# A change to a kernel

A Trainium2 kernel in Tile. Each change is traced through the code before it is run; then its result is given, and at the end why.

## The inputs

The reference program's inputs, by name, type and shape:

~~~text
L0_attn_x: float32 [4, 1024, 256]
L0_attn_wq: float32 [256, 256]
L0_attn_w_down: float32 [256, 128]
L0_attn_wk_up: float32 [128, 256]
L0_attn_wv_up: float32 [128, 256]
L0_attn_wo: float32 [256, 256]
L0_ffn_q_nw: float32 [255, 256]
L0_ffn_q_nb: float32 [255]
L0_ffn_q_w1: float32 [256, 256, 16]
L0_ffn_q_b1: float32 [256, 16]
L0_ffn_q_w2: float32 [256, 16, 256]
L0_ffn_q_b2: float32 [256, 256]
L0_ffn_k_nw: float32 [255, 256]
L0_ffn_k_nb: float32 [255]
L0_ffn_k_w1: float32 [256, 256, 16]
L0_ffn_k_b1: float32 [256, 16]
L0_ffn_k_w2: float32 [256, 16, 256]
L0_ffn_k_b2: float32 [256, 256]
L0_ffn_v_nw: float32 [255, 256]
L0_ffn_v_nb: float32 [255]
L0_ffn_v_w1: float32 [256, 256, 16]
L0_ffn_v_b1: float32 [256, 16]
L0_ffn_v_w2: float32 [256, 16, 256]
L0_ffn_v_b2: float32 [256, 256]
L0_ffn_f_nw: float32 [255, 256]
L0_ffn_f_nb: float32 [255]
L0_ffn_f_w1: float32 [256, 256, 16]
L0_ffn_f_b1: float32 [256, 16]
L0_ffn_f_w2: float32 [256, 16, 256]
L0_ffn_f_b2: float32 [256, 256]
~~~

## The kernel

This version passes the check below. Parts that the changes do not touch are left out, as marked.

~~~python
import math
from contextlib import ExitStack, contextmanager
from itertools import chain, islice
import numpy as np
import concourse.bacc as bacc
import concourse.bass as bass
import concourse.tile as tile
from concourse import mybir
from concourse._compat import with_exitstack
from concourse.bass_utils import run_bass_kernel_spmd
from concourse.bass_types import dram_disjoint_views
from concourse.masks import make_identity, make_upper_triangular
F32 = mybir.dt.float32
BF16 = mybir.dt.bfloat16
I32 = mybir.dt.int32
AF = mybir.ActivationFunctionType
ALU = mybir.AluOpType
AX = mybir.AxisListType
PSUM = bass.MemoryType.PSUM
DRAM = bass.MemoryType.DRAM
P = 128
B, T, E = 4, 1024, 256
NTOK = B * T
NT = NTOK // P
TPB = T // P
KC = E // P
DEPTH = 8
NODES = 2**DEPTH - 1
LEAVES = 2**DEPTH
LW = 16
EPB = P // LW
NBLK = LEAVES // EPB
BLK_LEVEL = 5
NGRP = (NTOK - NBLK) // P + NBLK
GCOL = 64
NSLOT = NGRP * P
FFFS = ("q", "k", "v", "f")
XW = E + 1
GT = 4
GTOK = GT * P
H = 16
HD = E // H
HPAD = 32
LAT = E // 2
PAGE = 64
NEG = -1.0e30
C_JC, C_G, C_B, C_N2, C_EID, C_PID = 0, 32, 96, 128, 256, 257
C_COLS = 258
def bc(ap, axis, n):
    v = ap.unsqueeze(axis)
    shape = list(v.shape)
    shape[axis] = n
    return v.to_broadcast(shape)
@with_exitstack
def macaron_kernel(ctx: ExitStack, tc: tile.TileContext, a: dict, out: bass.AP):
    nc = tc.nc
    const = ctx.enter_context(tc.tile_pool(name="const", bufs=1))
    resid = ctx.enter_context(tc.tile_pool(name="resid", bufs=1))
    dram = ctx.enter_context(tc.tile_pool(name="dram", bufs=1, space=DRAM))
    psum = {}
    @contextmanager
    def banks(pairs, singles, few=0):
        with ExitStack() as es:
            for key, bufs in (("two", pairs), ("big", singles), ("sm", few)):
                if bufs:
                    psum[key] = es.enter_context(
                        tc.tile_pool(name=f"p{key}", bufs=bufs, space=PSUM, reuse_waits="tile")
                    )
            if not few:
                psum["sm"] = psum["big"]
            yield
    n_psum = [0]
    def bank(key, shape):
        n_psum[0] += 1
        tag = "big" if psum[key] is psum["big"] else key
        return psum[key].tile(shape, F32, tag=tag, name=f"{key}{n_psum[0]}")
    def two(shape):
        return bank("two", shape)
    def big(shape):
        return bank("big", shape)
    def sm(shape):
        return bank("sm", shape)
    xres = resid.tile([P, NT, E], F32, name="xres")
    moments = [resid.tile([P, NT, 2], F32, name=f"moments{i}") for i in range(2)]
    xn = None
    ident = const.tile([P, P], F32, name="ident")
    make_identity(nc, ident)
    tri = const.tile([P, P], BF16, name="tri")
    make_upper_triangular(nc, tri, 1.0, diag=False)
    ones = const.tile([P, P], BF16, name="ones")
    nc.gpsimd.memset(ones, 1.0)
    cst = const.tile([P, C_COLS], F32, name="cst")
    nc.sync.dma_start(cst, a["cst"])
    pid = cst[:, C_PID : C_PID + 1]
    eid = const.tile([P, P], F32, name="eid")
    for e in range(EPB):
        nc.vector.memset(eid[:, e * LW : (e + 1) * LW], float(e))
    nwT = const.tile([P, KC, len(FFFS), 2 * P], F32, name="nwT")
    thr = const.tile([P, len(FFFS), 2], F32, name="thr")
    anc = const.tile([P, 2, LEAVES], BF16, name="anc")
    oneb = const.tile([P, 2], F32, name="oneb")
    leafs = const.tile([P, 2, NBLK + 2], BF16, name="leafs")
    mod32 = const.tile([P, 1], F32, name="mod32")
    with tc.tile_pool(name="nodes", bufs=2) as np_, banks(0, 8):
        nc.vector.memset(nwT[:, :, :, NODES:], 0.0)
        nc.vector.memset(thr, 0.0)
        for f, nm in enumerate(FFFS):
            pt = [sm([P, 2 * P]) for _ in range(KC)]
            for r in range(2):
                n = min(P, NODES - r * P)
                nw = np_.tile([P, E], F32, name="nw", bufs=8)
                nc.sync.dma_start(nw[:n], a[f"{nm}_nw"][r * P : r * P + n, :])
# ... lines 113 to 115 left out
                for c in range(KC):
                    nc.tensor.transpose(
                        pt[c][:, r * P : r * P + n], nw[:n, c * P : (c + 1) * P], ident[:n, :n]
                    )
            for c in range(KC):
                nc.vector.tensor_copy(nwT[:, c, f, :NODES], pt[c][:, :NODES])
        nc.vector.tensor_scalar_mul(thr, thr, -1.0)
        row = np_.tile([P, LEAVES], F32, name="row", bufs=1)
        nc.vector.tensor_scalar_mul(row[:, :P], cst[:, C_N2 : C_N2 + P], 0.5)
        nc.vector.tensor_scalar_add(row[:, P:], row[:, :P], float(P))
        num = np_.tile([P, 2], F32, name="num", bufs=1)
# ... lines 127 to 129 left out
        t1 = np_.tile([P, 1], F32, name="t1", bufs=1)
        for q in range(1, 4):
            nc.vector.tensor_scalar(t1, pid, 32.0 * q, -32.0, ALU.is_ge, ALU.mult)
            nc.vector.tensor_add(mod32, mod32, t1)
        nc.vector.tensor_add(mod32, mod32, pid)
        for r in range(2):
            wid = np_.tile([P, 1], F32, name="wid")
            lvl = np_.tile([P, 1], F32, name="lvl")
            nc.vector.memset(wid, float(LEAVES))
            nc.vector.memset(lvl, 1.0)
            for k in range(1, DEPTH + 1):
                for dst, step in ((wid, -(2.0 ** (DEPTH - k))), (lvl, 2.0 ** (k - 1))):
                    nc.vector.tensor_scalar(
                        t1, num[:, r : r + 1], 2.0**k - 1.0, step, ALU.is_ge, ALU.mult
                    )
                    nc.vector.tensor_add(dst, dst, t1)
            lo = np_.tile([P, 1], F32, name="lo")
# ... lines 147 to 149 left out
            part = np_.tile([P, LEAVES], F32, name="part")
            sign = np_.tile([P, LEAVES], F32, name="sign")
# ... lines 152 to 158 left out
        keep = np_.tile([P, 1], F32, name="keep", bufs=1)
        nc.vector.tensor_scalar(keep, pid, float(P - 1), None, ALU.is_lt)
        nc.vector.tensor_scalar(anc[:, 1, :], anc[:, 1, :], keep, None, ALU.mult)
        for r in range(2):
# ... lines 163 to 170 left out
            by = np_.tile([P, NBLK + 1], F32, name="by")
# ... lines 172 to 176 left out
            blk = np_.tile([P, 1], F32, name="blk")
# ... lines 178 to 181 left out
    for nm in FFFS[:3]:
        xs.append(dram.tile([NSLOT, XW], F32, name=f"xs_{nm}"))
        osrt.append(dram.tile([NSLOT, E], F32, name=f"os_{nm}"))
    xs.append(xs[0])
    osrt.append(osrt[0])
    zero = const.tile([P, XW], F32, name="zero")
    nc.vector.memset(zero, 0.0)
    def rows_moments(pool, dst, src):
        st = pool.tile([P, 6], F32, name="bn_st", tag="bn_st")
        nc.vector.bn_stats(st, src)
        nc.vector.bn_aggr(dst, st)
    def both_norms(pool, var, n):
        r = pool.tile([P, n], F32, name="ln_r", tag="ln_r")
# ... lines 195 to 197 left out
        s = pool.tile([P, n], F32, name="sd_r", tag="sd_r")
# ... lines 199 to 205 left out
    def transposed(pool, src, nm, bufs=None):
        pt = sm([P, KC, P])
        for c in range(KC):
            nc.tensor.transpose(pt[:, c, :], src[:, c * P : (c + 1) * P], ident)
        dst = pool.tile([P, KC, P], F32, name=nm, tag=nm, bufs=bufs)
        nc.scalar.copy(dst, pt)
        return dst
    def x_of(t):
        return xn[:, t, 1 : 1 + E]
    def row_of(f, t):
        lo = 1 - f % 2
        return xn[:, t, lo : lo + XW]
    def leaf_col(f):
        return 0 if f % 2 else E + 1
    def route(pool, f, t, oh, acc, leaf):
        xT = pool.tile([P, KC, GTOK], F32, name="xT", tag="xT")
# ... lines 222 to 230 left out
        bits = pool.tile([P, 2, GTOK], BF16, name="bits", tag="bits")
# ... lines 232 to 243 left out
        hot = pool.tile([P, 2, GTOK], BF16, name="hot", tag="hot")
# ... lines 245 to 271 left out
        nc.vector.tensor_copy(xn[:, t : t + GT, lc : lc + 1], pr[:, :, NBLK + 1 :])
    def routes(pool, f, oh, acc, leaf, before):
        n = NT // GT
        live = {}
        before(0)
        for k in range(n + 3):
            for j in (k - 1, k - 3, k, k - 2):
                if 0 <= j < n:
                    if j == k:
                        live[k] = route(pool, f, k * GT, oh, acc, leaf)
                    next(live[j], None)
            if k + 1 < n:
                before(k + 1)
    def place(pool, oh, acc, slot, gblk, sel):
        pc = sm([P, NBLK])
        nc.tensor.matmul(pc, ones, acc[:, NT], start=True, stop=True)
        cnt = pool.tile([P, NBLK], F32, name="cnt", tag="cnt")
        nc.vector.tensor_copy(cnt, pc)
        m1 = pool.tile([P, NBLK, NT], BF16, name="m1", tag="m1")
# ... lines 291 to 293 left out
        ng = pool.tile([P, NBLK], F32, name="ng", tag="ng")
        nc.vector.tensor_reduce(ng, m1, AX.X, ALU.add)
        gend = pool.tile([P, NBLK], F32, name="gend", tag="gend")
        onesf = cst[:, C_B + 1 : C_B + 2].to_broadcast([P, NBLK])
        nc.vector.tensor_tensor_scan(gend, onesf, ng, 0.0, ALU.mult, ALU.add)
        first = pool.tile([P, NBLK], F32, name="first", tag="first")
        nc.vector.tensor_sub(first, gend, ng)
        nc.vector.tensor_scalar_mul(first, first, float(P))
        for h in range(2):
# ... lines 303 to 306 left out
            row = pool.tile([P, NT // 2, NBLK], F32, name="row", tag="row")
            nc.vector.tensor_tensor(row, pr, bc(first, 1, NT // 2), ALU.add)
            nc.vector.tensor_tensor(row, row, oh[:, ts_, :], ALU.mult)
            sf = pool.tile([P, NT // 2], F32, name="sf", tag="sf", bufs=2)
            nc.vector.tensor_reduce(sf, row, AX.X, ALU.add)
            nc.vector.tensor_copy(slot[h], sf)
        gb = pool.tile([P, GCOL], F32, name="gb", tag="gb")
        for h in range(2):
            gs = slice(h * GCOL // 2, (h + 1) * GCOL // 2)
            m2 = pool.tile([P, GCOL // 2, NBLK], BF16, name="m2", tag="m1")
# ... lines 317 to 323 left out
    def slot_of(slot, t):
        h, i = divmod(t, NT // 2)
        return slot[h][:, i : i + 1]
    def scatter(f, slot):
        views = dram_disjoint_views(xs[f], NT)
        for t in range(NT):
            nc.gpsimd.indirect_dma_start(
                out=views[t],
                out_offset=bass.IndirectOffsetOnAxis(ap=slot_of(slot, t), axis=0),
                in_=row_of(f, t),
                in_offset=None,
            )
    def load_second(pool, f):
        w2 = pool.tile([P, NBLK, E], F32, name=f"w2_{FFFS[f]}", tag="w2")
        nc.sync.dma_start(w2, a[f"{FFFS[f]}_w2"].rearrange("(b e) l d -> (e l) b d", e=EPB))
        return w2
    def load_first(pool, f, w1, b1p):
        nm = FFFS[f]
        b1 = pool.tile([3 * NBLK, P], F32, name=f"b1_{nm}", tag="b1")
# ... lines 343 to 355 left out
        def load(hf, c):
            raw = pool.tile([P, P, LW], F32, name=f"raw_{nm}{hf}{c}", tag="raw", bufs=2)
            nc.sync.dma_start(raw, a[f"{nm}_w1"][hf * P : (hf + 1) * P, c * P : (c + 1) * P])
            return raw
# ... lines 360 to 378 left out
    PRE = 4
    REGS = 16
    def leaves(pool, f, w1, w2, b1p, sel, gblk, func):
        x0, lf = (1, 0) if f % 2 else (0, E)
        blk = {}
        def load(g):
            xg = pool.tile([P, XW], F32, name="xg", tag="xg", bufs=PRE + 2)
            nc.sync.dma_start(xg, xs[f][g * P : (g + 1) * P, :])
            return xg
        def turn(xg):
            pa = sm([P, KC, P])
            for c in range(KC):
                nc.tensor.transpose(pa[:, c, :], xg[:, x0 + c * P : x0 + (c + 1) * P], ident)
            xT = pool.tile([P, KC, P], F32, name="xgT", tag="xgT", bufs=3)
            nc.vector.tensor_copy(xT, pa)
            return xT
        def hidden(g, xg, xT):
# ... lines 396 to 413 left out
            hm = pool.tile([P, P], F32, name="hm", tag="hm", bufs=3)
# ... lines 415 to 418 left out
        def active(hm):
            pt = sm([P, P])
            nc.tensor.transpose(pt, hm, ident)
            hid = pool.tile([P, P], F32, name="hid", tag="hid", bufs=3)
            nc.scalar.activation(hid, pt, func)
            return hid
        def result(g, hid):
            po = sm([P, E])
            nc.tensor.matmul(po, hid, w2[:, bass.ds(blk.pop(g), 1), :], start=True, stop=True)
            og = pool.tile([P, E], F32, name="og", tag="og", bufs=4)
            nc.scalar.copy(og, po)
            nc.sync.dma_start(osrt[f][g * P : (g + 1) * P, :], og)
# ... lines 431 to 444 left out
    def fetch(pool, f, t, slot, bufs=3):
        y = pool.tile([P, E], F32, name=f"y_{FFFS[f]}", tag=f"y_{FFFS[f]}", bufs=bufs)
        nc.gpsimd.indirect_dma_start(
            out=y,
            out_offset=None,
            in_=osrt[f],
            in_offset=bass.IndirectOffsetOnAxis(ap=slot_of(slot, t), axis=0),
        )
        return y
    def fetch_b2(pool, f, t, leaf, bufs=3):
        b2 = pool.tile([P, E], F32, name=f"b2_{FFFS[f]}", tag=f"b2_{FFFS[f]}", bufs=bufs)
        nc.gpsimd.indirect_dma_start(
            out=b2,
            out_offset=None,
            in_=a[f"{FFFS[f]}_b2"],
            in_offset=bass.IndirectOffsetOnAxis(ap=leaf[:, t : t + 1], axis=0),
        )
        return b2
    def score(pool, qT, kT, i):
        ps = two([P, T])
        for n0 in range(0, T, 512):
# ... lines 466 to 473 left out
        mx = pool.tile([P, 1], F32, name="mx", tag="mx")
        nc.vector.tensor_reduce(mx, ps, AX.X, ALU.max)
        nc.vector.tensor_scalar_mul(mx, mx, -1.0 / math.sqrt(E))
        pr = pool.tile([P, T], F32, name="pr", tag="pr")
        rs = pool.tile([P, 1], F32, name="rs", tag="rs")
        nc.scalar.activation(pr, ps, AF.Exp, bias=mx, scale=1.0 / math.sqrt(E), accum_out=rs)
        nc.vector.reciprocal(rs, rs)
        return pr, rs
    def weigh(pool, vb, t, pr, rs):
        pT = pool.tile([P, TPB, P], F32, name="pT", tag="pT")
        hb = TPB // 2
        for h, copy in enumerate((nc.vector.tensor_copy, nc.scalar.copy)):
            pt = sm([P, hb, P])
            for j in range(hb):
                n0 = (h * hb + j) * P
                nc.tensor.transpose(pt[:, j, :], pr[:, n0 : n0 + P], ident)
            copy(pT[:, h * hb : (h + 1) * hb], pt)
        po = sm([P, E])
        for j in range(TPB):
            nc.tensor.matmul(po, pT[:, j, :], vb[:, j, :], start=(j == 0), stop=(j == TPB - 1))
        nc.vector.scalar_tensor_tensor(x_of(t), po, rs, x_of(t), ALU.mult, ALU.add)
    def ffn(first: bool, last: bool):
        nonlocal xn
        def drain(*gens):
            for g in gens:
                for _ in g:
                    pass
        def stage(es, name, bufs, side="left"):
            return es.enter_context(
                tc.tile_pool(name=name, bufs=bufs, side=side, reuse_waits="tile")
            )
        with ExitStack() as es:
            xn = stage(es, "xnp", 1).tile([P, NT, E + 2], F32, name="xn")
            idx = stage(es, "idx", 1)
            slot, leaf, gblk, sel, b1p = [], [], [], [], []
            for nm in FFFS:
                slot.append(
                    [idx.tile([P, NT // 2], I32, name=f"slot_{nm}{h}") for h in range(2)]
                )
                leaf.append(idx.tile([P, NT], I32, name=f"leaf_{nm}"))
                gblk.append(idx.tile([1, GCOL], I32, name=f"gblk_{nm}"))
                sel.append(idx.tile([3 * NBLK, GCOL], BF16, name=f"sel_{nm}"))
                b1p.append(idx.tile([3 * NBLK, P], BF16, name=f"b1p_{nm}"))
            def hots_of(pool, f, bufs):
                nm = FFFS[f]
                oh = pool.tile([P, NT, NBLK], BF16, name=f"oh_{nm}", tag="oh", bufs=bufs)
                acc = pool.tile([P, NT + 1, NBLK], BF16, name=f"acc_{nm}", tag="acc", bufs=bufs)
                nc.vector.memset(acc[:, 0], 0.0)
                return oh, acc
            qs = ExitStack()
            with ExitStack() as ws, banks(0, 8):
                wp, raw, lp = stage(ws, "w", 1), stage(ws, "raw", 1), stage(ws, "leaves", 2)
                def w1_of(f):
                    return wp.tile([P, KC, NBLK, P], F32, name=f"w1_{FFFS[f]}", tag="w1")
                with ExitStack() as hs:
                    hp, pp = stage(hs, "head", 2), stage(hs, "place", 1)
                    scale = None
                    if first:
                        mom = hp.tile([P, NT, 2], F32, name="mom", bufs=1)
# ... lines 533 to 570 left out
                    hot = hots_of(pp, 1, 2)
                    routes(hp, 1, *hot, leaf[1], lambda k: drain(islice(build, 3)))
                    drain(build)
                    place(pp, *hot, slot[1], gblk[1], sel[1])
                    scatter(1, slot[1])
                    drain(leaves(lp, 0, w1, w2, b1p[0], sel[0], gblk[0], AF.Relu))
                    w2 = load_second(wp, 1)
                    w1 = w1_of(1)
                    build = load_first(raw, 1, w1, b1p[1])
                    next(build)
                    hot = hots_of(pp, 2, 2)
                    routes(hp, 2, *hot, leaf[2], lambda k: drain(islice(build, 3)))
                    drain(build)
                    place(pp, *hot, slot[2], gblk[2], sel[2])
                    scatter(2, slot[2])
                    drain(leaves(lp, 1, w1, w2, b1p[1], sel[1], gblk[1], AF.Relu))
                w2 = load_second(wp, 2)
                w1 = w1_of(2)
                build = load_first(raw, 2, w1, b1p[2])
                hot_f = hots_of(stage(es, "hot_f", 1, "right"), 3, 1)
                head = stage(qs, "qk", 1, "right")
                early = stage(ws, "early", 2)
                qT0 = head.tile([P, KC, T], F32, name="qT0")
                kT0 = head.tile([P, KC, T], F32, name="kT0")
                def turned(pool, f, t, dst, bufs=3):
                    y, b2 = fetch(pool, f, t, slot[f], bufs), fetch_b2(pool, f, t, leaf[f], bufs)
                    yield
                    nc.vector.tensor_add(y, y, b2)
                    pt = sm([P, KC, P])
                    for c in range(KC):
                        nc.tensor.transpose(pt[:, c, :], y[:, c * P : (c + 1) * P], ident)
                    nc.scalar.copy(dst, pt)
                def first_batch():
                    for f, dst in ((1, kT0), (0, qT0)):
                        for i in range(TPB):
                            yield turned(early, f, i, dst[:, :, i * P : (i + 1) * P], 2)
                drain(build)
                coming, gen = [], first_batch()
                for k, _ in enumerate(leaves(lp, 2, w1, w2, b1p[2], sel[2], gblk[2], AF.Relu)):
                    if k % 3 == 0:
                        coming.append(next(gen, iter(())))
                        for g in coming[-2:]:
                            next(g, None)
                drain(*coming)
                for g in gen:
                    drain(g)
            with qs, ExitStack() as ats, banks(2, 4):
                ap = stage(ats, "attn", 2)
                ready = {}
                def values(b):
                    vb = ap.tile([P, TPB, E], F32, name="vb", tag="vb")
                    for i in range(TPB):
                        t = b * TPB + i
                        y, b2 = fetch(ap, 2, t, slot[2]), fetch_b2(ap, 2, t, leaf[2])
                        nc.vector.tensor_add(vb[:, i, :], y, b2)
                    return vb
                def gather(b):
                    qT = ap.tile([P, KC, T], F32, name="qT", tag="qT")
                    kT = ap.tile([P, KC, T], F32, name="kT", tag="kT")
                    vb = ap.tile([P, TPB, E], F32, name="vb", tag="vb")
                    ready[b] = qT, kT, vb
                    for i in range(TPB):
                        t = b * TPB + i
                        for f, dst in ((0, qT), (1, kT)):
                            drain(turned(ap, f, t, dst[:, :, i * P : (i + 1) * P]))
                        y, b2 = fetch(ap, 2, t, slot[2]), fetch_b2(ap, 2, t, leaf[2])
                        nc.vector.tensor_add(vb[:, i, :], y, b2)
                        yield
                ready[0] = qT0, kT0, values(0)
                late = None
                paths = []
                for b in range(B):
                    ahead = gather(b + 1) if b + 1 < B else iter(())
                    qT, kT, vb = ready.pop(b)
                    for i in range(TPB):
                        now = b * TPB + i, vb, *score(ap, qT, kT, i)
                        next(ahead, None)
                        if late:
                            t, v, *pr = late
                            weigh(ap, v, t, *pr)
                            for path in paths:
                                next(path, None)
                            if t % GT == GT - 1:
                                paths.append(route(ap, 3, t - GT + 1, *hot_f, leaf[3]))
                        late = now
                    drain(ahead)
                t, v, *pr = late
                weigh(ap, v, t, *pr)
                drain(*paths, route(ap, 3, t - GT + 1, *hot_f, leaf[3]))
            with ExitStack() as fs, banks(0, 8):
                wp, raw = stage(fs, "w_f", 1), stage(fs, "raw_f", 1)
                pp, lp, ep = stage(fs, "place_f", 1), stage(fs, "leaves_f", 2), stage(fs, "end", 2)
                w1 = wp.tile([P, KC, NBLK, P], F32, name="w1_f", tag="w1")
                build = load_first(raw, 3, w1, b1p[3])
                next(build)
                w2 = load_second(wp, 3)
                place(pp, *hot_f, slot[3], gblk[3], sel[3])
                scatter(3, slot[3])
                drain(build)
                def settle():
                    for t in range(NT):
                        b2 = fetch_b2(ep, 3, t, leaf[3], bufs=4)
                        yield
                        for add in (x_of(t), b2):
                            nc.vector.scalar_tensor_tensor(
                                xres[:, t, :], add, 0.5, xres[:, t, :], ALU.mult, ALU.add
                            )
                        yield
                settling = settle()
                for _ in leaves(lp, 3, w1, w2, b1p[3], sel[3], gblk[3], AF.Gelu):
                    next(settling, None)
                drain(settling)
                for t in range(NT):
                    y = fetch(ep, 3, t, slot[3], bufs=4)
                    nc.vector.scalar_tensor_tensor(
                        xres[:, t, :], y, 0.5, xres[:, t, :], ALU.mult, ALU.add
                    )
                    if last:
                        nc.sync.dma_start(
                            out[t // TPB, (t % TPB) * P : (t % TPB + 1) * P, :], xres[:, t, :]
                        )
                    else:
                        rows_moments(ep, moments[0][:, t, :], xres[:, t, :])
    def attention():
        QB = 4
        QN = QB * P
        MROW, PROW = HD, HD + 1
        with ExitStack() as es:
            es.enter_context(banks(0, 6, 2))
            wp = es.enter_context(tc.tile_pool(name="aw", bufs=1, reuse_waits="tile"))
            ap = es.enter_context(tc.tile_pool(name="mla", bufs=2, reuse_waits="tile"))
            wq = wp.tile([P, KC, E], F32, name="wq_sb")
            nc.sync.dma_start(wq, a["wq"].rearrange("(c p) n -> p c n", p=P))
            wd = wp.tile([P, KC, LAT], F32, name="wd_sb")
            nc.sync.dma_start(wd, a["w_down"].rearrange("(c p) n -> p c n", p=P))
            wkv = wp.tile([P, 2, E], F32, name="wkv_sb")
            nc.sync.dma_start(wkv[:, 0, :], a["wk_up"])
            nc.sync.dma_start(wkv[:, 1, :], a["wv_up"])
            wo = wp.tile([P, KC, E], F32, name="wo_sb")
            nc.sync.dma_start(wo, a["wo"].rearrange("(c p) n -> p c n", p=P))
            rope = wp.tile([P, TPB, 2, HD], F32, name="rope_sb")
            nc.sync.dma_start(rope, a["rope"])
            kpad = wp.tile([P, H, HPAD], F32, name="kpad")
            qpad = wp.tile([P, H, HPAD], F32, name="qpad")
            mpad = wp.tile([P, H, HPAD], F32, name="mpad")
            for pad in (kpad, qpad, mpad):
                nc.vector.memset(pad, 0.0)
            nc.vector.memset(kpad[:, :, MROW : MROW + 1], 1.0)
            qhide = wp.tile([P, TPB, TPB], F32, name="qhide")
            khide = wp.tile([P, TPB, TPB], F32, name="khide")
            for hide in (qhide, khide):
                nc.vector.memset(hide, 0.0)
            for i in range(TPB):
                nc.vector.memset(qhide[:PAGE, i, i : i + 1], NEG)
                nc.vector.memset(khide[PAGE:, i, i : i + 1], 1.0)
            vpads = []
            for n in range(2):
                v = wp.tile([P, TPB, H, HPAD], F32, name=f"vpad{n}")
                nc.gpsimd.memset(v, 0.0)
                nc.gpsimd.memset(v[:, :, :, HD : HD + 1], 1.0)
                vpads.append(v)
            def rotate(dst, src, i):
                s2 = src.rearrange("p h (w s) -> p h w s", s=2)
                tmp = ap.tile([P, H, HD], F32, name="rtmp", tag="rtmp", bufs=1)
                t2 = tmp.rearrange("p h (w s) -> p h w s", s=2)
                sn = rope[:, i, 1, :].rearrange("p (w s) -> p w s", s=2)
                nc.vector.tensor_tensor(dst[:, :, :HD], src, bc(rope[:, i, 0, :], 1, H), ALU.mult)
                for s in range(2):
                    nc.vector.tensor_tensor(
                        t2[:, :, :, s], s2[:, :, :, 1 - s], bc(sn[:, :, s], 1, H), ALU.mult
                    )
                nc.gpsimd.tensor_add(dst[:, :, :HD], dst[:, :, :HD], tmp)
                hide = qhide if dst is qpad else khide
                nc.gpsimd.tensor_copy(dst[:, :, PROW : PROW + TPB], bc(hide[:, i, :], 1, H))
            def heads_out(src):
                pt = sm([P, H // 4, P])
                for hg in range(H // 4):
                    nc.tensor.transpose(
                        pt[:, hg, :],
                        src[:, 4 * hg : 4 * hg + 4, :].rearrange("p h d -> p (h d)"),
                        ident,
                    )
                return pt
            mv = moments[0]
            rstd = wp.tile([P, NT], F32, name="rstd")
            nc.vector.tensor_scalar_add(rstd, mv[:, :, 1], 1e-5)
            nc.scalar.activation(rstd, rstd, AF.Sqrt)
            nc.vector.reciprocal(rstd, rstd)
            qTs, kTs = {}, {}
            def prepare(b, i):
                v, t = vpads[b % 2], b * TPB + i
                if i == 0:
                    qTs[b] = ap.tile([P, H // 4, T], F32, name="qTh", tag="qTh")
                    kTs[b] = ap.tile([P, H // 4, T], F32, name="kTh", tag="kTh")
                z = ap.tile([P, E], F32, name="z", tag="z")
                nc.vector.tensor_scalar(
                    z, xres[:, t, :], mv[:, t, 0:1], rstd[:, t : t + 1], ALU.subtract, ALU.mult
                )
                zT = transposed(ap, z, "zT")
                yield
                pl = sm([LAT, P])
                for c in range(KC):
                    nc.tensor.matmul(
                        pl, wd[:, c, :], zT[:, c, :], start=(c == 0), stop=(c == KC - 1)
                    )
                lat = ap.tile([LAT, P], F32, name="lat", tag="lat")
                nc.scalar.copy(lat, pl)
                yield
                pq = sm([P, H, HD])
                for c in range(KC):
                    nc.tensor.matmul(
                        pq, zT[:, c, :], wq[:, c, :], start=(c == 0), stop=(c == KC - 1)
                    )
                rotate(qpad, pq, i)
                yield
                pk = sm([P, 2, H, HD])
                nc.tensor.matmul(pk, lat, wkv, start=True, stop=True)
                rotate(kpad, pk[:, 0], i)
                nc.scalar.copy(v[:, i, :, :HD], pk[:, 1])
                yield
                nc.scalar.copy(qTs[b][:, :, i * P : (i + 1) * P], heads_out(qpad))
                yield
                nc.scalar.copy(kTs[b][:, :, i * P : (i + 1) * P], heads_out(kpad))
            mxs = {}
            def largest(b, i, hg, c, pair):
                qT, kT, w = qTs[b], kTs[b], (i + 1) * P
                if (b, i) not in mxs:
                    mxs[b, i] = ap.tile([P, 2, H], F32, name="mxh", tag="mxh")
                n0 = 512 * c
                n = min(512, w - n0)
                for u in range(2 * pair, 2 * pair + 2):
                    r, h = HPAD * u, 4 * hg + u
                    ps = big([P, 512])
                    nc.tensor.matmul(
                        ps[:, :n],
                        qT[r : r + HPAD, hg, i * P : (i + 1) * P],
                        kT[r : r + HPAD, hg, n0 : n0 + n],
                        start=True,
                        stop=True,
                    )
                    nc.vector.tensor_reduce(
                        mxs[b, i][:, c, h : h + 1], ps[:, :n], AX.X, ALU.max
                    )
            def guard(b, i):
                mx = mxs.pop((b, i))
                if i >= QB:
                    nc.vector.tensor_max(mx[:, 0], mx[:, 0], mx[:, 1])
                nc.gpsimd.tensor_scalar_mul(mpad[:, :, MROW], mx[:, 0], -1.0)
                yield
                q = qTs[b][:, :, i * P : (i + 1) * P]
                nc.vector.tensor_tensor(q, heads_out(mpad), q, ALU.add)
            def weights(b, qb, hg, j, pair, pTs):
                qT, kT = qTs[b], kTs[b]
                off = max(0, (j - QB * qb) * P)
                pT = ap.tile([P, 2, QN], F32, name="pTh", tag="pTh", bufs=6)
                for u in range(2):
                    r = HPAD * (2 * pair + u)
                    ps = big([P, 512])
                    nc.tensor.matmul(
                        ps[:, off:],
                        kT[r : r + HPAD, hg, j * P : (j + 1) * P],
                        qT[r : r + HPAD, hg, qb * QN + off : (qb + 1) * QN],
                        start=True,
                        stop=True,
                    )
                    nc.scalar.activation(
                        pT[:, u, off:], ps[:, off:], AF.Exp, scale=1.0 / math.sqrt(HD)
                    )
                pTs[j, pair] = pT
            def weigh(b, qb, hg, j, pTs, acc):
                off = max(0, (j - QB * qb) * P)
                for pair in range(2):
                    pT = pTs.pop((j, pair))
                    for u in range(2):
                        r = HPAD * (2 * pair + u)
                        nc.tensor.matmul(
                            acc[r : r + HPAD, off:],
                            vpads[b % 2][:, j, 4 * hg + 2 * pair + u, :],
                            pT[:, u, off:],
                            start=(j == 0),
                            stop=(j == QB * qb + QB - 1),
                        )
            def finish(b, i, ou, n):
                pt = sm([P, H, HPAD])
                for hg in range(H // 4):
                    nc.tensor.transpose(
                        pt[:, 4 * hg : 4 * hg + 4, :].rearrange("p h d -> p (h d)"),
                        ou[:, hg, n * P : (n + 1) * P],
                        ident,
                    )
                rs = ap.tile([P, H], F32, name="rsh", tag="rsh")
                nc.vector.reciprocal(rs, pt[:, :, HD])
                o = ap.tile([P, H, HD], F32, name="o", tag="o", bufs=1)
                nc.vector.tensor_tensor(o, pt[:, :, :HD], bc(rs, 2, HD), ALU.mult)
                yield 1.5
                oT = transposed(ap, o.rearrange("p h d -> p (h d)"), "oT")
                yield 0.5
                px = sm([P, E])
                for c in range(KC):
                    nc.tensor.matmul(
                        px, oT[:, c, :], wo[:, c, :], start=(c == 0), stop=(c == KC - 1)
                    )
                t = b * TPB + i
                nc.vector.tensor_add(xres[:, t, :], px, xres[:, t, :])
                rows_moments(ap, moments[1][:, t, :], xres[:, t, :])
            def scores_stream():
                tiles = [(b, i) for b in range(B) for i in range(TPB)]
                for _ in prepare(*tiles[0]):
                    pass
                guarding = iter(())
                for (b, i), after in zip(tiles, [*tiles[1:], None]):
                    ahead = prepare(*after) if after else iter(())
                    for hg in range(H // 4):
                        for c in range(-(-(i + 1) * P // 512)):
                            largest(b, i, hg, c, 0)
                            yield
                            largest(b, i, hg, c, 1)
                            next(ahead, None)
                            if hg:
                                next(guarding, None)
                            yield
                    for _ in ahead:
                        pass
                    for _ in guarding:
                        pass
                    guarding = guard(b, i)
                    next(guarding)
                    if i % QB == QB - 1:
                        for _ in guarding:
                            pass
            def weights_stream():
                ways_out = iter(())
                for b in range(B):
                    for qb in range(TPB // QB):
                        ou = ap.tile([P, H // 4, QN], F32, name="ou", tag="ou", bufs=2)
                        for hg in range(H // 4):
                            acc = sm([P, QN])
                            pTs = {}
                            last = QB * qb + QB - 1
                            for j in range(last + 1):
                                weights(b, qb, hg, j, 1, pTs)
                                yield
                                weights(b, qb, hg, j, 0, pTs)
                                if j:
                                    weigh(b, qb, hg, j - 1, pTs, acc)
                                next(ways_out, None)
                                yield
                            weigh(b, qb, hg, last, pTs, acc)
                            nc.scalar.copy(ou[:, hg, :], acc)
                        for _ in ways_out:
                            pass
                        ways_out = chain(*[finish(b, QB * qb + n, ou, n) for n in range(QB)])
                for _ in ways_out:
                    pass
            LAG = 64
            ss, ws = scores_stream(), weights_stream()
            for n in range(384 + LAG):
                if n < 384:
                    next(ss)
                if n >= LAG:
                    next(ws)
            for stream in (ss, ws):
                for _ in stream:
                    pass
    ffn(first=True, last=False)
    attention()
    ffn(first=False, last=True)
def _constants():
    p = np.arange(P, dtype=np.float32)[:, None]
    cst = np.zeros((P, C_COLS), np.float32)
    cst[:, C_JC : C_JC + NT] = np.arange(NT) * P
# ... lines 942 to 945 left out
    cst[:, C_PID : C_PID + 1] = p
    inv = 1.0 / 10000.0 ** (np.arange(0, HD, 2, dtype=np.float32) / HD)
    ang = np.outer(np.arange(T, dtype=np.float32), inv)
    cos, sin = np.cos(ang).astype(np.float32), np.sin(ang).astype(np.float32)
    tab = np.stack([np.repeat(cos, 2, 1), np.stack([-sin, sin], -1).reshape(T, HD)], 1)
    rope = np.ascontiguousarray(tab.reshape(TPB, P, 2, HD).transpose(1, 0, 2, 3))
    return {"cst": cst, "rope": rope}
_NAMES = {f"L0_attn_{n}": n for n in ("x", "wq", "w_down", "wk_up", "wv_up", "wo")}
_NAMES |= {
    f"L0_ffn_{f}_{n}": f"{f}_{n}" for f in FFFS for n in ("nw", "nb", "w1", "b1", "w2", "b2")
}
def kernel(**inputs):
# ... lines 958 to 960 left out
    aps = {
        n: nc.dram_tensor(f"in_{n}", v.shape, mybir.dt.from_np(v.dtype), kind="ExternalInput").ap()
        for n, v in arrays.items()
    }
    out = nc.dram_tensor("out_0", (B, T, E), F32, kind="ExternalOutput").ap()
    with tile.TileContext(nc) as tc:
        macaron_kernel(tc, aps, out)
    r = run_bass_kernel_spmd(nc, [{f"in_{n}": v for n, v in arrays.items()}], core_ids=[0])
    return r.results[0]["out_0"]
~~~

## The check

Each version is built for the chip and then run in the instruction-level simulator with its race detector on. The run must end, and the outputs must be finite and agree with the reference within bounds. A version can fail by a data race, a semaphore race, a deadlock, NaN or inf, wrong values, a read of memory that it has not written, or a refusal by the build. The simulator fills memory that was never written with NaN and refuses most reads of bytes that still belong to an earlier tile. Tile gives a tile its slot at its first write; tiles of one tag take their slots in the order in which the code first writes them, while other ready work may be reordered; a deadlock over slots is found when the kernel is built.

## Change 1, to the kernel above

~~~diff
--- before.py
+++ after.py
@@ -712,8 +712,8 @@
             nc.sync.dma_start(rope, a["rope"])
             kpad = wp.tile([P, H, HPAD], F32, name="kpad")
             qpad = wp.tile([P, H, HPAD], F32, name="qpad")
-            mpad = wp.tile([P, H, HPAD], F32, name="mpad")
-            for pad in (kpad, qpad, mpad):
+            mpads = [wp.tile([P, QB, 4, HPAD], F32, name=f"mpad{n}") for n in range(2)]
+            for pad in (kpad, qpad, *mpads):
                 nc.vector.memset(pad, 0.0)
             nc.vector.memset(kpad[:, :, MROW : MROW + 1], 1.0)
             qhide = wp.tile([P, TPB, TPB], F32, name="qhide")
@@ -791,15 +791,17 @@
                 nc.scalar.copy(qTs[b][:, :, i * P : (i + 1) * P], heads_out(qpad))
                 yield
                 nc.scalar.copy(kTs[b][:, :, i * P : (i + 1) * P], heads_out(kpad))
-            mxs = {}
-            def largest(b, i, hg, c, pair):
-                qT, kT, w = qTs[b], kTs[b], (i + 1) * P
-                if (b, i) not in mxs:
-                    mxs[b, i] = ap.tile([P, 2, H], F32, name="mxh", tag="mxh")
+            mxs, outs = {}, {}
+            def maxima(b, hg):
+                if (b, hg) not in mxs:
+                    mxs[b, hg] = ap.tile([P, TPB, 2, 4], F32, name="mxh", tag="mxh")
+                return mxs[b, hg]
+            def largest(b, hg, i, c, pair):
+                qT, kT = qTs[b], kTs[b]
                 n0 = 512 * c
-                n = min(512, w - n0)
+                n = min(512, (i + 1) * P - n0)
                 for u in range(2 * pair, 2 * pair + 2):
-                    r, h = HPAD * u, 4 * hg + u
+                    r = HPAD * u
                     ps = big([P, 512])
                     nc.tensor.matmul(
                         ps[:, :n],
@@ -809,20 +811,25 @@
                         stop=True,
                     )
                     nc.vector.tensor_reduce(
-                        mxs[b, i][:, c, h : h + 1], ps[:, :n], AX.X, ALU.max
-                    )
-            def guard(b, i):
-                mx = mxs.pop((b, i))
-                if i >= QB:
-                    nc.vector.tensor_max(mx[:, 0], mx[:, 0], mx[:, 1])
-                nc.gpsimd.tensor_scalar_mul(mpad[:, :, MROW], mx[:, 0], -1.0)
+                        maxima(b, hg)[:, i, c, u : u + 1], ps[:, :n], AX.X, ALU.max
+                    )
+            def guard(b, hg, qb):
+                mx = maxima(b, hg)[:, qb * QB : (qb + 1) * QB]
+                if qb:
+                    nc.vector.tensor_max(mx[:, :, 0], mx[:, :, 0], mx[:, :, 1])
+                nc.gpsimd.tensor_scalar_mul(mpads[qb][:, :, :, MROW], mx[:, :, 0], -1.0)
                 yield
-                q = qTs[b][:, :, i * P : (i + 1) * P]
-                nc.vector.tensor_tensor(q, heads_out(mpad), q, ALU.add)
-            def weights(b, qb, hg, j, pair, pTs):
+                pt = sm([P, QB, P])
+                for n in range(QB):
+                    nc.tensor.transpose(
+                        pt[:, n, :], mpads[qb][:, n].rearrange("p h d -> p (h d)"), ident
+                    )
+                q = qTs[b][:, hg, qb * QN : (qb + 1) * QN]
+                nc.vector.tensor_tensor(q, pt.rearrange("p n t -> p (n t)"), q, ALU.add)
+            def weights(b, hg, qb, j, pair):
                 qT, kT = qTs[b], kTs[b]
                 off = max(0, (j - QB * qb) * P)
-                pT = ap.tile([P, 2, QN], F32, name="pTh", tag="pTh", bufs=6)
+                pT = ap.tile([P, 2, QN], F32, name="pTh", tag="pTh", bufs=5)
                 for u in range(2):
                     r = HPAD * (2 * pair + u)
                     ps = big([P, 512])
@@ -836,35 +843,41 @@
                     nc.scalar.activation(
                         pT[:, u, off:], ps[:, off:], AF.Exp, scale=1.0 / math.sqrt(HD)
                     )
-                pTs[j, pair] = pT
-            def weigh(b, qb, hg, j, pTs, acc):
+                return pT
+            def weigh(b, hg, qb, j, pTs, acc):
                 off = max(0, (j - QB * qb) * P)
                 for pair in range(2):
-                    pT = pTs.pop((j, pair))
                     for u in range(2):
                         r = HPAD * (2 * pair + u)
                         nc.tensor.matmul(
                             acc[r : r + HPAD, off:],
                             vpads[b % 2][:, j, 4 * hg + 2 * pair + u, :],
-                            pT[:, u, off:],
+                            pTs[pair][:, u, off:],
                             start=(j == 0),
                             stop=(j == QB * qb + QB - 1),
                         )
-            def finish(b, i, ou, n):
-                pt = sm([P, H, HPAD])
-                for hg in range(H // 4):
+            def level(b, hg, qb, acc):
+                ou = ap.tile([P, QN], F32, name="ou", tag="ou")
+                nc.scalar.copy(ou, acc)
+                yield
+                if b not in outs:
+                    outs[b] = ap.tile([P, TPB, H, HD], F32, name="o", tag="o")
+                pt = sm([P, QB, 4, HPAD])
+                for n in range(QB):
                     nc.tensor.transpose(
-                        pt[:, 4 * hg : 4 * hg + 4, :].rearrange("p h d -> p (h d)"),
-                        ou[:, hg, n * P : (n + 1) * P],
-                        ident,
-                    )
-                rs = ap.tile([P, H], F32, name="rsh", tag="rsh")
-                nc.vector.reciprocal(rs, pt[:, :, HD])
-                o = ap.tile([P, H, HD], F32, name="o", tag="o", bufs=1)
-                nc.vector.tensor_tensor(o, pt[:, :, :HD], bc(rs, 2, HD), ALU.mult)
-                yield 1.5
-                oT = transposed(ap, o.rearrange("p h d -> p (h d)"), "oT")
-                yield 0.5
+                        pt[:, n].rearrange("p h d -> p (h d)"), ou[:, n * P : (n + 1) * P], ident
+                    )
+                rs = ap.tile([P, QB, 4], F32, name="rsh", tag="rsh")
+                nc.vector.reciprocal(rs, pt[:, :, :, HD])
+                nc.vector.tensor_tensor(
+                    outs[b][:, qb * QB : (qb + 1) * QB, 4 * hg : 4 * hg + 4, :],
+                    pt[:, :, :, :HD],
+                    bc(rs, 3, HD),
+                    ALU.mult,
+                )
+            def finish(b, i):
+                oT = transposed(ap, outs[b][:, i].rearrange("p h d -> p (h d)"), "oT")
+                yield
                 px = sm([P, E])
                 for c in range(KC):
                     nc.tensor.matmul(
@@ -873,64 +886,88 @@
                 t = b * TPB + i
                 nc.vector.tensor_add(xres[:, t, :], px, xres[:, t, :])
                 rows_moments(ap, moments[1][:, t, :], xres[:, t, :])
-            def scores_stream():
-                tiles = [(b, i) for b in range(B) for i in range(TPB)]
-                for _ in prepare(*tiles[0]):
-                    pass
-                guarding = iter(())
-                for (b, i), after in zip(tiles, [*tiles[1:], None]):
-                    ahead = prepare(*after) if after else iter(())
-                    for hg in range(H // 4):
-                        for c in range(-(-(i + 1) * P // 512)):
-                            largest(b, i, hg, c, 0)
-                            yield
-                            largest(b, i, hg, c, 1)
-                            next(ahead, None)
-                            if hg:
-                                next(guarding, None)
-                            yield
-                    for _ in ahead:
+            UNIT, LAG = 12, 10
+            by_width = [
+                (1, 0), (0, 0), (3, 0), (4, 0), (5, 0), (6, 0),
+                (7, 0), (2, 0), (5, 1), (4, 1), (7, 1), (6, 1),
+            ]
+            by_tile = [(i, c) for i in range(TPB) for c in range(1 + i // QB)]
+            units = [(b, hg) for b in range(B) for hg in range(H // 4)]
+            ways = [(qb, j) for qb in range(TPB // QB) for j in range(QB * (qb + 1))]
+            def in_turn(gens, wide):
+                live = []
+                gens = iter(gens)
+                while True:
+                    while len(live) < wide:
+                        g = next(gens, None)
+                        if g is None:
+                            break
+                        live.append(g)
+                    if not live:
+                        return
+                    g = live.pop(0)
+                    if next(g, g) is not g:
+                        live.append(g)
+                    yield
+            urgent, ways_out = [], []
+            acc, behind = None, None
+            prep = iter(())
+            for n in range(len(units) * UNIT + LAG):
+                first = n < UNIT
+                if n % (4 * UNIT) == LAG + 1 and n // (4 * UNIT) + 1 < B:
+                    b = n // (4 * UNIT) + 1
+                    prep = chain(*[prepare(b, i) for i in range(TPB)])
+                s = w = None
+                if n < len(units) * UNIT:
+                    s = (*units[n // UNIT], *(by_tile if first else by_width)[n % UNIT])
+                    if first and s[3] == 0:
+                        for _ in prepare(0, s[2]):
+                            pass
+                if n >= LAG:
+                    m = n - LAG
+                    w = (*units[m // UNIT], *ways[m % UNIT])
+                pTs = [None, None]
+                for wave in range(2):
+                    if w:
+                        pTs[1 - wave] = weights(*w, 1 - wave)
+                    if s:
+                        largest(*s, wave)
+                    if wave == 0:
+                        if behind:
+                            (b, hg, qb, j), pTb = behind
+                            if j == 0:
+                                acc = sm([P, QN])
+                            weigh(b, hg, qb, j, pTb, acc)
+                            if j == QB * qb + QB - 1:
+                                urgent.append(level(b, hg, qb, acc))
+                                next(urgent[-1])
+                                if qb and hg == H // 4 - 1:
+                                    ways_out.append(
+                                        in_turn([finish(b, i) for i in range(TPB)], 2)
+                                    )
+                        next(prep, None)
+                        if n % 3 == 0:
+                            next(prep, None)
+                    elif urgent:
+                        next(urgent.pop(0), None)
+                    elif ways_out and next(ways_out[0], ways_out) is ways_out:
+                        ways_out.pop(0)
+                behind = (w, pTs) if w else None
+                if s:
+                    at = (7, 11) if not first else (3, 11)
+                    for qb in range(2):
+                        if n % UNIT == at[qb]:
+                            g = guard(*s[:2], qb)
+                            next(g)
+                            urgent.insert(0, g)
+                if n % (4 * UNIT) == 4 * UNIT - 1:
+                    for _ in prep:
                         pass
-                    for _ in guarding:
-                        pass
-                    guarding = guard(b, i)
-                    next(guarding)
-                    if i % QB == QB - 1:
-                        for _ in guarding:
-                            pass
-            def weights_stream():
-                ways_out = iter(())
-                for b in range(B):
-                    for qb in range(TPB // QB):
-                        ou = ap.tile([P, H // 4, QN], F32, name="ou", tag="ou", bufs=2)
-                        for hg in range(H // 4):
-                            acc = sm([P, QN])
-                            pTs = {}
-                            last = QB * qb + QB - 1
-                            for j in range(last + 1):
-                                weights(b, qb, hg, j, 1, pTs)
-                                yield
-                                weights(b, qb, hg, j, 0, pTs)
-                                if j:
-                                    weigh(b, qb, hg, j - 1, pTs, acc)
-                                next(ways_out, None)
-                                yield
-                            weigh(b, qb, hg, last, pTs, acc)
-                            nc.scalar.copy(ou[:, hg, :], acc)
-                        for _ in ways_out:
-                            pass
-                        ways_out = chain(*[finish(b, QB * qb + n, ou, n) for n in range(QB)])
-                for _ in ways_out:
-                    pass
-            LAG = 64
-            ss, ws = scores_stream(), weights_stream()
-            for n in range(384 + LAG):
-                if n < 384:
-                    next(ss)
-                if n >= LAG:
-                    next(ws)
-            for stream in (ss, ws):
-                for _ in stream:
+            (b, hg, qb, j), pTb = behind
+            weigh(b, hg, qb, j, pTb, acc)
+            ways_out.append(in_turn([finish(b, i) for i in range(TPB)], 3))
+            for g in [*urgent, level(b, hg, qb, acc), *ways_out]:
+                for _ in g:
                     pass
     ffn(first=True, last=False)
     attention()
~~~

### Trace

1. The diff, hunk by hunk.
 - `mpad` becomes `mpads`, two `[P, QB, 4, HPAD]` tiles in pool `aw`.
 - `mxh` becomes `[P, TPB, 2, 4]` per (b, hg), tag `mxh`, bufs 2. `largest` is re-indexed.
 - `guard` works per (b, hg, qb), with four transposes into one `sm` bank and one add into `qTs`.
 - `weights` returns its tile, and tag `pTh` falls from 6 to 5 bufs. `weigh` takes a pair.
 - `level` is new, with `ou` `[P, QN]` and `o` `[P, TPB, H, HD]`, both bufs 2. `finish` keeps only the output projection.
 - The two streams become one loop over `len(units) * UNIT + LAG` = 202 trips, followed by a tail.

2. `mpads` and `mxh`. Both `mpads` are zeroed by `for pad in (kpad, qpad, *mpads)`. They carry distinct names, as `vpads` do. `guard` writes only column MROW = 16, so all other columns keep 0.
 Is every `mxh` element written before `guard` reads it? In the first unit `by_tile` gives (0,0)..(3,0) at n = 0..3 and the remaining eight pairs at 4..11, and `at` is (3, 11). In later units `by_width` has (2,0) at index 7, and tiles 0, 1 and 3 come earlier. Indices 8..11 hold the four c = 1 pairs, and `at` is (7, 11). Column c = 1 is read only under `if qb`, where tiles 4..7 have both chunks. Each trip calls `largest` for waves 0 and 1, covering u = 0..3, before the guard block. All are written.

3. Does the in-place add to q land between the last maximum and the first weight? `next(g)` runs at trip 12u+7, and `urgent.insert(0, g)` places the rest in wave 1 of trip 12u+8. Weights of qb 0 start at 12u+10. For qb 1 the add is at 12u+12 and the weights start at m % 12 = 4, trip 12u+14. In unit 0 the adds are at trips 4 and 12, the weights at 10 and 14. `largest` on those tiles of that hg is over by then, and the other hg columns are untouched. The transposed rows are 32h+16, matching `HPAD * u + MROW`. `qpad` leaves that row 0 and `kpad` holds 1 there, so the sum is the negated maximum. Operands: one PSUM input, one SBUF input and an SBUF output on VectorE. The gpsimd multiply stays in SBUF.

4. Are q, k and v ready? In unit 0 `prepare(0, s[2])` is exhausted whenever c = 0, so tile i exists before `largest` on tile i; tile 7 comes at n = 10. For b = 1 the chain is created at n = 11. It has 40 yields against about 49 `next` calls up to n = 47, where `for _ in prep` drains any remainder. Scores of b = 1 start at n = 48.
 Reuse: b = 2 is prepared from n = 59. Weights of b = 0 end at m = 47, trip 57, and their `weigh` comes in wave 0 of trip 58. So the code reads `qTs[0]`, `kTs[0]` and `vpads[0]` for the last time before `prepare(2, 0)` writes into those slots. For b = 3 the figures shift by 48. At n = 155 the test `< B` fails. The list comprehension binds `b` at once, so a later rebinding of `b` does not matter.

5. `acc` and `pTh`. For unit 0, m = 0 is trip 10; at trip 11 `behind` has j = 0 and `acc = sm([P, QN])`. qb 0 ends with j = 3 at trip 14, and `next(urgent[-1])` emits the copy to `ou` at once. qb 1 has j = 0 at trip 15 and j = 7 at trip 22. Per quadrant `start` comes at j = 0 with off = 0. The Trainium skill's PSUM page says `first_mm` clears the bank over the quadrants written, so four heads in four quadrants do not clear each other.
 `pTh`: two tiles from the previous trip plus one new one are live before `weigh`, and the last is made after it. Three of five suffice. The range read, `off:`, equals the range written.

6. Can `urgent` run out of order or starve? Guards are popped at trips ≡ 8 and 0 mod 12 (4 and 0 for the first). Levels are appended in wave 0 at ≡ 2 and 10 and popped in wave 1 of the same trip. None coincide. `ways_out` is reached only under `elif`, so at trip 58 the last `level` of b = 0 runs before any `finish(0, i)`. All 128 (tile, head) blocks of `outs[0]` are written by then. `outs[2]` is first written at trip 110, and `finish` of b = 0, 16 steps from trip 59, is long over.
 The multiply in `level` has free shape [4, 4, 16] on all operands. `bc(rs, 3, HD)` yields that shape, within the three dimensions of the tensor-tensor layout, and only `pt` is in PSUM.

7. `sm` has two banks, and `acc` holds one for up to eight trips. Does another `sm` tile wait on a later one? Each use in `prepare`, `guard`, `level` and `finish` is written and read out within one generator segment. Inside the loop `in_turn(..., 2)` goes A1, B1, A2, B2, C1, D1, so two `oT` slots match two live tiles. That closes the loop body.

8. The tail uses `in_turn(..., 3)` while `oT` keeps bufs 2. The code order is A1, B1, C1, A2, so C's `nc.scalar.copy(dst, pt)` needs the slot that A2's matmuls free, and those come later in the code. Is that a cycle?
 C's bank `pt` takes the slot of A's `pt`, already copied out. A2's `px` takes the slot of B's `pt`, also copied out, since B's `oT` has the second slot. `acc` was released by the copy to `ou`, because `level` precedes `*ways_out` in the list. A2's matmuls need `oT` of A, `wo` and that bank, and nothing from C's copy. They are ready work on another engine and may go ahead. Their end frees A's `oT`, C's copy proceeds and frees C's bank for B2's `px`. `oT` first writes remain in order A, B, C. The next triple, D1, E1, F1, D2, repeats the pattern. No cycle forms.

9. Other tail values. The last trip is n = 201, m = 191: unit 15, (1, 7). The tail weighs it, levels it and finishes b = 3. The in-loop `hg == H // 4 - 1` branch never fires for that unit, so `finish` is not run twice.

10. Space, in bytes per partition padded to 32.
 - Visible `const`: 13,120. `resid`: 33,280.
 - `aw`: weights and rope 8,192, kpad and qpad 4,096, mpads 4,096, hides 512, vpads 32,768, rstd 128; together 49,792.
 - `mla`: rtmp 1,024, qTh and kTh 65,536, z 2,048, zT 2,048, lat 1,024, mxh 512, pTh 20,480, ou 4,096, rsh 128, o 16,384, oT 2,048, bn_st 64; together 115,392.
 The total is 211,584. The Trainium skill's SBUF page leaves 224 − 16, about 208 KiB, so about 1,200 remain. The same sum before the change is 210,304, so growth is 1,280. A hidden constant tile above about 1,200 bytes would break this, and none shows. PSUM is 6 + 2 banks; each new `sm` tile is exactly 2 KiB.

11. Weighing. The schedule offsets agree trip by trip, and every new read has a writer before it. The riskiest new access is the third `oT` of the tail. It closes on A2 needing only a free `sm` bank and an already written `oT`. The next risk is the margin of about 1,200 bytes. The forecast is that the version passes.

Verdict before the run: it passes the check (chance of passing: 85 in 100).

### Result

The version passed the check.

## Why change 1 passed

A near version deadlocked:

~~~text
DeadlockException: Deadlock detected!
Tile o_18548 (needed by I-18556, InstTensorTensor from kernel.py::872) is waiting for a slot of tag 'o' (without tag= or offset=, a tile's tag is its name) of pool 'mla' (bufs=2); all of that tag's slots are held by o_14635, o_16652.
Tile sm3098_18828 (needed by I-18829, InstMatmult from kernel.py::852) is waiting for a slot of tag 'sm' of pool 'psm' (bufs=2); all of that tag's slots are held by sm3026_18549, sm3093_18807.
[cut]
~~~

From that version to this one:

~~~diff
--- before.py
+++ after.py
@@ -1,5 +1,5 @@
 import math
 from contextlib import ExitStack, contextmanager
-from itertools import islice
+from itertools import chain, islice
 import numpy as np
 import concourse.bacc as bacc
@@ -917,5 +917,5 @@
                 if n % (4 * UNIT) == LAG + 1 and n // (4 * UNIT) + 1 < B:
                     b = n // (4 * UNIT) + 1
-                    prep = in_turn([prepare(b, i) for i in range(TPB)], 2)
+                    prep = chain(*[prepare(b, i) for i in range(TPB)])
                 s = w = None
                 if n < len(units) * UNIT:
@@ -951,6 +951,6 @@
                     elif urgent:
                         next(urgent.pop(0), None)
-                    elif ways_out:
-                        next(ways_out[0], None)
+                    elif ways_out and next(ways_out[0], ways_out) is ways_out:
+                        ways_out.pop(0)
                 behind = (w, pTs) if w else None
                 if s:
~~~

The place most easily broken is the release of the two `o` slots. `outs[b]` is first written in `level` and last read by the `finish` generators of that b, so `outs[3]` needs the slot of `outs[1]`. Here `next(ways_out[0], ways_out) is ways_out` detects an exhausted queue and `ways_out.pop(0)` brings up the next. The finishes of b = 1 are queued at trip 106 and stepped from 107, while `level` first writes `outs[3]` at trip 158.

The near version has `next(ways_out[0], None)` and never pops. Once b = 0 is done, every later call hits the same empty generator, so the finishes of b = 1 and b = 2 are emitted only in the tail. `outs[2]` still gets the slot of `outs[0]`. The tile that the message shows waiting, o_18548, is then likely `outs[3]`, with `outs[1]` and `outs[2]` in o_14635 and o_16652. I-18556 cannot write, so its PSUM input, likely sm3026_18549, stays held. sm3098_18828, likely an `acc` in `weigh`, waits for an `sm` slot. The finishes that would free `o` need `sm` tiles later in that tag's order, which closes the cycle. The deciding rule, first writes of one tag in code order, is the stated behaviour of Tile; the message shows the two tags held.

On a chip. No chip run of this version is shown, and a pass in the simulator leaves that open.

The trace in hindsight. Step 6 comes nearest to the deciding place: it orders `outs[2]` (trip 110) after the finishes of b = 0, which holds in the near version too. It does not follow `outs[3]` against the finishes of b = 1, nor name the `pop(0)` that lets them run. Step 8's reasoning about a third `oT` with two slots stands, and the build confirms that no cycle forms there. Step 10's sums recount to 211,584 bytes, about 1,200 below the limit; its doubt about a left-out constant tile is settled by the build.

To carry over. When a loop steps a queue of generators whose last reads free the slots of a tag, check that an exhausted generator leaves the head, and place each batch's last read before the first write of the tile that takes its slot, through the last batch.
